# A change to a kernel

A Trainium2 kernel in Tile for eight cores. Each change is traced through the code before it is run; then its result is given, and at the end why.

## The inputs

From the reference program:

~~~python
kernel_name = 'mk_conv_preact_d2_conv_nchw256_c8e142'
~~~

The reference program's inputs, by name, type and shape, before any split over the cores:

~~~text
x: bfloat16 [8, 256, 96, 96]
L0_conv_w1: bfloat16 [256, 256]
L0_conv_b1: bfloat16 [256]
L0_conv_w2: bfloat16 [256, 256]
L0_conv_b2: bfloat16 [256]
L0_conv_w3: bfloat16 [256, 256]
L0_conv_b3: bfloat16 [256]
L0_conv_w_out: bfloat16 [256, 256]
L0_conv_temperature: bfloat16 [8, 1, 1]
L1_conv_Wq: bfloat16 [32, 256]
L1_conv_bq: bfloat16 [32]
L1_conv_Wk: bfloat16 [32, 256]
L1_conv_bk: bfloat16 [32]
L1_conv_Wv: bfloat16 [256, 256]
L1_conv_bv: bfloat16 [256]
~~~

## The kernel

This version passes the check below. Parts that the changes do not touch are left out, as marked.

~~~python
import math
import concourse.bass as bass
from concourse import mybir
from concourse.libnrt import PhysicalAddress, get_dma_mask_from_physical, logical_to_physical_core_id
from concourse.masks import make_block_diagonal, make_identity
AF = mybir.ActivationFunctionType
OP = mybir.AluOpType
AX = mybir.AxisListType
BF = mybir.dt.bfloat16
F32 = mybir.dt.float32
ET = mybir.EngineType
B, C, H, W = 8, 256, 96, 96
N = H * W
NC = 8
NS = N // NC
NT = NS // 128
NH = 2
QW = NS // 4
# ... lines 19 to 30 left out
class Plan:
# ... lines 32 to 35 left out
    def op(self, engine, us, fn, pri, need=(), out=None, take=None, free=(), also=(), lag=0.2, table=None):
        takes = list(also) + ([(take, out)] if take else [])
        for ring, key in takes:
            self.ring_of[key] = ring
        self.ops.append(dict(engine=engine, us=us, fn=fn, pri=pri, need=list(need), out=out, takes=takes, free=list(free), lag=lag, table=table))
    def emit(self):
        todo = sorted(range(len(self.ops)), key=lambda i: (self.ops[i]["pri"], i))
        at, idle, table, gone = {}, {}, None, []
        now = 0.0
        while todo:
# ... lines 46 to 64 left out
            if o["table"]:
                us += 1.28 if table != o["table"] else 0.0
                table = o["table"]
# ... lines 68 to 76 left out
def kernel(tc, ins, outs):
# ... lines 78 to 80 left out
    PE, ACT, DVE, POOL, SP = nc.tensor, nc.scalar, nc.vector, nc.gpsimd, nc.sync
# ... lines 82 to 84 left out
    def bc(ap, shape):
        return ap.to_broadcast(shape)
    const = tc.sbuf_pool(name="const", bufs=1)
    with const as cp:
        WO = cp.tile([128, 2, 256], BF, name="WO")
        WV = cp.tile([128, 2, 256], BF, name="WV")
        rows = cp.tile([1, 4 * 256 + 64 + 8], BF, name="rows")
# ... lines 92 to 98 left out
        def shift(b, ps, cc, sem):
            def turn(g):
                p = ps([128, 4, 256], BF)
                for i in range(4):
                    for ct in range(2):
                        PE.transpose(p[:H, i, ct * 128:(ct + 1) * 128], in_=xs[:, b, ct, (g + i) * W:(g + i + 1) * W], identity=ident[:])
                xT = cp.tile([H, 4, 256], BF, name="xT", tag="xT", bufs=2)
                DVE.tensor_copy(xT[:], p[:H])
                return xT
            snd = cp.tile([128, 8, XW], BF, name="snd", tag="snd", bufs=2)
            xT = turn(0)
            for g in range(0, RW, 4):
                nxt = turn(g + 4) if g + 4 < RW else None
                for ct in range(2):
# ... lines 113 to 116 left out
                    ACT.copy(dst.rearrange("p s m h -> p h s m"), f[:, :, H - 1::-1].rearrange("p h (s m) -> p h s m", s=8))
# ... lines 118 to 125 left out
        with psA as pa, sbA as sa:
# ... lines 127 to 133 left out
            X = sx_.tile([128, 2, H, W], BF, name="X")
# ... lines 135 to 138 left out
            def ld(r, eng):
                src = xb if eng is SP else xb2
                for j in range(2):
                    eng.dma_start(out=X[:, j, r[0]:r[1], :], in_=src[:, j, r[0]:r[1], :])
            ld(lo[0], SP)
            ld(hi[0], ACT)
            for nm, t in (("L0_conv_w1", W1), ("L0_conv_w2", W2), ("L0_conv_w3", W3)):
                SP.dma_start(out=t[:], in_=ins[nm].rearrange("(j p) c -> p j c", p=128))
            off = {}
            o = 0
            for nm in ("L0_conv_b1", "L0_conv_b2", "L0_conv_b3", "L1_conv_bv", "L1_conv_bq", "L1_conv_bk"):
                n = ins[nm].shape[0]
                ACT.dma_start(out=rows[0:1, o:o + n], in_=ins[nm].rearrange("(o n) -> o n", o=1))
                off[nm] = o
                o += n
            off["t"] = o
            ACT.dma_start(out=rows[0:1, o:o + 8], in_=ins["L0_conv_temperature"].rearrange("h a b -> (a b) h"))
# ... lines 156 to 163 left out
            for b in range(B):
                SP.dma_start(
                    out=xs[:, b],
                    in_=x[b].rearrange("(j c) h w -> c j (h w)", j=2)[:, :, bass.ds(pid_s * NS, NS)],
                )
            ident = cp.tile([128, 128], BF, name="ident")
            make_identity(nc, ident[:])
            nident = cp.tile([128, 128], BF, name="nident")
            DVE.tensor_scalar(nident[:], ident[:], -1.0, None, OP.mult)
            identf = sa.tile([128, 128], F32, name="identf")
            DVE.tensor_copy(identf[:], ident[:])
            ones = cp.tile([128, 128], BF, name="ones")
            DVE.memset(ones[:], 1.0)
            onesf = cp.tile([1, 1], F32, name="onesf")
            DVE.memset(onesf[:], 1.0)
            def tp(shape, dt=F32):
                return pa.tile(shape, dt, tag="tp", bufs=4, name="tp")
# ... lines 181 to 187 stand in the diff
                    for m in range(2):
                        PE.transpose(p[:, k, m * 128:(m + 1) * 128], in_=src[:, m, k * 128:(k + 1) * 128], identity=ident[:])
                ACT.copy(dst[:, :, o0:o0 + 256], p[:])
            psG = tc.psum_pool(name="psG", bufs=1)
# ... lines 192 to 199 left out
            EH = sx_.tile([128, 2, 2, 258], BF, name="EH")
            chunks = [(i, min(i + 6, 48)) for i in range(1, 48, 6)]
            views = {}
            def evenodd(ck):
                if ck < len(chunks):
# ... lines 205 to 208 left out
                    o_ = X[:, :, h0:h1]
                    for t, op in ((e[:, :, 0:nh], OP.add), (o_, OP.subtract)):
                        DVE.tensor_tensor(t[:, :, :, 1:96], X[:, :, h0:h1, 1:96], X[:, :, a0:a1:-1, 95:0:-1], op)
                        DVE.tensor_tensor(t[:, :, :, 0], X[:, :, h0:h1, 0], X[:, :, a0:a1:-1, 0], op)
                    views[ck] = (e[:, :, 0:nh].rearrange("p j h w -> p j (h w)"), o_.rearrange("p j h w -> p j (h w)"))
                elif ck == len(chunks):
                    for t, op in ((ez, OP.add), (oz, OP.subtract)):
                        for i, h in enumerate((0, 48)):
                            DVE.tensor_tensor(t[:, :, i, 1:96], X[:, :, h, 1:96], X[:, :, h, 95:0:-1], op)
                            DVE.tensor_tensor(t[:, :, i, 0:1], X[:, :, h, 0:1], X[:, :, h, 0:1], op)
                    views[ck] = (ez[:].rearrange("p j h w -> p j (h w)"), oz[:].rearrange("p j h w -> p j (h w)"))
            work = []
            for ck, (h0, h1) in enumerate(chunks):
# ... lines 222 to 226 left out
            def turn2(i):
                ck, two, _ = work[i]
                e, o_ = views[ck]
                p = tp([128, 2, 2, 256], BF)
                for q, (s0, sz) in enumerate(two):
                    for eo, src in enumerate((e, o_)):
                        for j in range(2):
                            PE.transpose(p[:sz, q, eo, j * 128:(j + 1) * 128], in_=src[:, j, s0:s0 + sz], identity=ident[:])
                EO = EOs[i % NEO]
                szm = max(sz for _, sz in two)
                cpy = DVE.tensor_copy if i % 2 else ACT.copy
                if all(sz == szm for _, sz in two):
                    cpy(EO[:szm, 0:len(two), :, 0:256], p[:szm, 0:len(two)])
                else:
                    for q, (_, sz) in enumerate(two):
                        cpy(EO[:sz, q, :, 0:256], p[:sz, q])
            def gram(i):
                ck, two, _ = work[i]
                EO = lt = EOs[i % NEO]
                if ck == len(chunks):
                    lt = EH
                    DVE.tensor_scalar(lt[:96, :, :, 0:256], EO[:96, :, :, 0:256], 0.5, None, OP.mult)
                for q, (_, n) in enumerate(two):
                    st, last = i == 0 and q == 0, i + 1 == len(work) and q + 1 == len(two)
                    l, r = lt[:, q], EO[:, q]
# ... lines 252 to 269 left out
            g8 = cp.tile([128, 128], F32, name="g8")
            make_block_diagonal(nc, g8[:], 8)
            bd32 = cp.tile([128, 128], F32, name="bd32")
            make_block_diagonal(nc, bd32[:], 32)
            negm = cp.tile([128, 128], F32, name="negm")
            DVE.tensor_scalar(negm[:], bd32[:], -1.0, 1e30, OP.add, OP.mult)
# ... lines 276 to 290 left out
            DVE.tensor_tensor(e0[:], e0[:], bd32[:], OP.mult)
# ... lines 292 to 297 left out
            DVE.tensor_scalar(ang[:, 0], ang[:, 1], -1.0, 32.0, OP.mult, OP.add)
            DVE.tensor_tensor(ang[:, 0], ang[:, 0], ang[:, 1], OP.min)
            DVE.tensor_scalar(ang[:, 0], ang[:, 0], -1.0, 8.0, OP.mult, OP.add)
            DVE.tensor_scalar(ang[:, 1], ang[:, 1], -1.0, 16.0, OP.mult, OP.add)
            ACT.activation(ang[:], ang[:], AF.Sin, scale=PI / 16)
            FC = sa.tile([128, 2, 128], BF, name="FC")
            DVE.scalar_tensor_tensor(FC[:], ang[:], 1.0 / 32, bc(bd32[:].rearrange("p (u d) -> p u d", u=1), [128, 2, 128]), OP.mult, OP.mult)
# ... lines 305 to 307 left out
            DVE.tensor_scalar(scr[:, 1], hcol[:], -1.0, 48.0, OP.mult, OP.add)
            ACT.activation(sc_h[:], scr[:], AF.Sin, scale=PI / 96)
            SEL = cp.tile([8, 4, H], BF, name="SEL")
# ... lines 311 to 318 left out
            for q in range(4):
                DVE.tensor_scalar(selt[:], sc_h[0:8, 1], r4f[:, q ^ 1:(q ^ 1) + 1], 1.0 if q % 2 else -1.0, OP.mult, OP.mult)
                DVE.scalar_tensor_tensor(SEL[:, q], sc_h[0:8, 0], r4f[:, q:q + 1], selt[:], OP.mult, OP.add)
# ... lines 322 to 324 left out
            pre = cp.tile([128, RW], F32, name="pre")
# ... lines 326 to 333 left out
            DVE.tensor_scalar(th[:, 0], dif[:], hp[:, 0:1], None, OP.add)
            DVE.scalar_tensor_tensor(th[:, 1], th[:, 0], -1.0, th[:, 0], OP.mult, OP.max)
            DVE.tensor_scalar(th[:, 1], th[:, 1], -1.0, 4608.0, OP.mult, OP.add)
# ... lines 337 to 344 left out
            CT = cp.tile([H, RW, H + 1], BF, name="CT")
            DVE.memset(CT[:, :, H:H + 1], 1.0)
            ACT.dma_start(out=CT[:, :, 0:H], in_=bass.AP(tensor=trd.tensor, offset=trd.offset, ap=[[1, H], [2 * H, RW], [1, H]]))
            cols_p = tp([128, 512])
            cols = cp.tile([128, 8], F32, name="cols")
# ... lines 350 to 373 stand in the diff
            junk = sa.tile([128, 128], F32, name="junk")
            dg = sa.tile([128, 4], F32, name="dg")
            DVE.tensor_copy(st[:, 0:1], G[0][:, 256:257])
            DVE.tensor_copy(st[:, 1:2], G[1][:, 128:129])
            for i, (g, col0) in enumerate(((0, 0), (2, 0), (1, 0), (3, 0))):
                DVE.scalar_tensor_tensor(junk[:], G[g][:, 0:128], 0.5, identf[:], OP.mult, OP.mult, accum_out=dg[:, i:i + 1])
            DVE.tensor_tensor(st[:, 2:3], dg[:, 0:1], dg[:, 1:2], OP.add)
            DVE.tensor_tensor(st[:, 3:4], dg[:, 2:3], dg[:, 3:4], OP.add)
# ... lines 382 to 385 left out
            ACT.copy(ur[:, 0], up[:, 0:256])
# ... lines 387 to 395 left out
            DVE.tensor_tensor(var[:], mom[:, 2:4], var[:], OP.subtract)
            DVE.tensor_scalar(var[:], var[:], 0.0, 1e-5, OP.max, OP.add)
# ... lines 398 to 401 left out
            DVE.scalar_tensor_tensor(dm[:], st[:, 0:2], 1.0 / N, mom[:, 0:2], OP.mult, OP.subtract)
            dmb = sa.tile([128, 2], BF, name="dmb")
            DVE.tensor_copy(dmb[:], dm[:])
            nm = sa.tile([128, 2, 2], BF, name="nm")
            DVE.tensor_scalar(nm[:, :, 0], mom[:, 0:2], -1.0, None, OP.mult)
            DVE.scalar_tensor_tensor(nm[:, :, 1], mom[:, 0:2], -1.0, nm[:, :, 0], OP.mult, OP.subtract)
# ... lines 408 to 411 left out
            ACT.copy(Qs[:, 0:256], G[2][:, 0:256])
            ACT.copy(Qs[:, 256:384], G[3][:, 0:128])
            SR = sa.tile([128, 2, 2, 256], BF, name="SR")
            for t, op in enumerate((OP.add, OP.subtract)):
# ... lines 416 to 418 left out
            for t in range(2):
                PE.transpose(srp[:, t], in_=SR[:, t, 0, 128:256], identity=ident[:])
            ACT.copy(SR[:, :, 1, 0:128], srp[:])
# ... lines 422 to 435 left out
            ACT.copy(T[:].rearrange("p a b -> p (a b)"), tp_[:])
            bp = tp([128, 512])
            for ct in range(2):
                for k in range(2):
                    PE.matmul(bp[:, ct:ct + 1], lhsT=WsT[:, k, ct * 128:(ct + 1) * 128], rhs=dmb[:, k:k + 1], start=k == 0, stop=k == 1)
            for k in range(2):
                PE.matmul(bp[:, 256:512], lhsT=bc(dmb[:, k:k + 1], [128, 128]), rhs=WsT[:, k, 256:512], start=k == 0, stop=k == 1)
            be1 = sa.tile([128, 2], F32, name="be1")
            DVE.tensor_tensor(be1[:], bp[:, 0:2], cols[:, 0:2], OP.add)
            be2 = sa.tile([128, 256], F32, name="be2")
            DVE.tensor_tensor(be2[:], bp[:, 256:512], b2b[:], OP.add)
# ... lines 447 to 449 left out
            for ct in range(2):
                for k in range(2):
                    PE.matmul(npp[:, ct:ct + 1], lhsT=prod[:, k, ct * 128:(ct + 1) * 128], rhs=ones[:, 0:1], start=k == 0, stop=k == 1)
            for k in range(2):
                PE.matmul(npp[:, 256:512], lhsT=ones[:], rhs=prod[:, k, 256:512], start=k == 0, stop=k == 1)
            nq = sa.tile([128, 2], F32, name="nq")
            DVE.tensor_tensor(nq[:], nbe1[:], be1[:], OP.mult)
            DVE.tensor_tensor(nq[:], nq[:], npp[:, 0:2], OP.add)
# ... lines 458 to 460 left out
            DVE.tensor_tensor(nk[:], nk[:], npp[:, 256:512], OP.add)
# ... lines 462 to 466 left out
            DVE.tensor_tensor(nq[:], nq[:], cols[:, 4:6], OP.mult)
# ... lines 468 to 470 left out
            qk = tp([128, 512])
# ... lines 472 to 475 left out
            for ct in range(2):
                sl = slice(ct * 128, (ct + 1) * 128)
                for k in range(2):
                    PE.matmul(qk[:, sl], lhsT=WsT[:, k, sl], rhs=T[:, k, sl], start=k == 0, stop=k == 1)
            for ct in range(2):
                sl = slice(ct * 128, (ct + 1) * 128)
                DVE.scalar_tensor_tensor(L[:, ct], be2[:, sl], nbe1[:, ct:ct + 1], qk[:, sl], OP.mult, OP.add)
                DVE.scalar_tensor_tensor(L[:, ct], L[:, ct], nq[:, ct:ct + 1], nk[:, sl], OP.mult, OP.mult)
                DVE.tensor_tensor(L[:, ct], L[:, ct], negm[:], OP.add)
            DVE.tensor_reduce(mx[:], L[:], AX.X, OP.max, negate=True)
            for ct in range(2):
                ACT.activation(L[:, ct], L[:, ct], AF.Exp, bias=mx[:, ct:ct + 1], accum_out=sm[:, ct:ct + 1])
# ... lines 488 to 494 left out
            ACT.copy(GT[:, :, 0], gp[:, :, 0])
            DVE.tensor_tensor(GT[:, :, 1], gp[:, :, 1], bc(e0[:].rearrange("p (u d) -> p u d", u=1), [128, 2, 128]), OP.add)
# ... lines 497 to 505 left out
            for q in range(4):
                sl = slice(q * 128, (q + 1) * 128)
                PE.matmul(c1p[:, q:q + 1], lhsT=GT[:, q // 2, q % 2], rhs=b3c[:, q // 2:q // 2 + 1], start=True, stop=False)
                for k in range(2):
                    for z in range(2):
                        PE.matmul(c1p[:, q:q + 1], lhsT=mineM[:, k, sl], rhs=nm[:, k, z:z + 1], start=False, stop=k == 1 and z == 1)
            DVE.tensor_copy(cf[:], c1p[:, 0:4])
            DVE.tensor_copy(mine[:, 1024:1028], cf[:])
            DVE.tensor_tensor(mine[:, 1028:1032], cf[:], mine[:, 1024:1028], OP.subtract)
            with tc.collective(replica_groups=GROUPS, shared_outs=[gath[:]], sems=1) as cc:
                inc = cc.remote_dma_broadcast_einops(gath[:], mine[:], remote_sem=cc.sems[0], repeat="R p f -> S p R f")
                cc.wait_inc(cc.sems[0], inc, acquire=[gath[:]])
            wtrans(WO, WOT, 0)
            wtrans(WV, WVT, 0)
            p = tp([128, 2, 64], BF)
# ... lines 521 to 529 stand in the diff
                        pass
            psS.__exit__(None, None, None)
            with tc.sbuf_pool(name="sbB", bufs=1) as sb, tc.psum_pool(name="psB", bufs=1) as pb:
                def big():
                    return pb.tile([128, 2, 512], F32, tag="big", bufs=2, name="big")
                def sml(shape, dt=F32):
                    return tp(shape, dt)
                def t_(name, shape, dt, bufs=2):
                    return sb.tile(shape, dt, name=name, tag=name, bufs=bufs)
                def hf(ap, h):
                    return ap[:, h * HF:(h + 1) * HF].rearrange("p (a n) -> p a n", a=2)
                stas = [sb.tile([128, 8, 4], F32, name=f"sta{i}") for i in range(4)]
                kxas = [sb.tile([128, 8, 128], BF, name=f"kxa{i}") for i in range(2)]
                lands = [nc.dram_tensor(f"land{i}", [128, 7 * NS], BF) for i in range(2 * B)]
                shared = [t[:] for t in (*stas, *kxas, xh)] + [t[:, :] for t in lands]
                plan = Plan({"big": 2, "sml": 4, "t": 2, "z": ZB, "x1T": 2, "snd": 2, "xT": 2, "tab": 2, "h": 1, "kxa": 2})
# ... lines 546 to 552 left out
                def shift_ops(b):
                    d = {}
                    pri = (b - 2) * 100
                    def turn(g):
                        def pe():
                            d["p", g] = p = sml([128, 4, 256], BF)
                            for i in range(4):
                                for ct in range(2):
                                    PE.transpose(p[:H, i, ct * 128:(ct + 1) * 128], in_=xs[:, b, ct, (g + i) * W:(g + i + 1) * W], identity=ident[:])
# ... lines 562 to 568 stand in the diff
                            if g == 0 and ct == 0:
                                d["snd"] = cp.tile([128, 8, XW], BF, name="snd", tag="snd", bufs=2)
                            d["f", g, ct] = f = sml([128, 4, 128])
                            for i in range(4):
                                PE.matmul(f[:, i, 0:H + 1], lhsT=d["xT", g][:, i, ct * 128:(ct + 1) * 128], rhs=CT[:, g + i], start=True, stop=True)
                        def act():
                            f = d["f", g, ct]
                            dst = d["snd"][:, :, ct * 144:(ct + 1) * 144].rearrange("p s (m h) -> p s m h", h=RW)[:, :, :, g:g + 4]
# ... lines 577 to 583 stand in the diff
                    def send():
                        sem = cc.sems[4 * B + b]
                        inc = cc.remote_dma_broadcast_einops(xh[:, b], d["snd"][:], remote_sem=sem, rearrange="R p S f -> S p R f")
                        cc.wait_inc(sem, inc, acquire=[xh[:, b]])
# ... lines 588 to 592 left out
                    op("POOL", 0.5, send, pri, need=[("hX", b, g, ct) for g in range(0, RW, 4) for ct in range(2)], out=("xh", b), lag=8.0, free=[("hS", b)])
                def sum_ops(b):
# ... lines 595 to 597 left out
                    x1 = xs[:, b]
                    have = [("xh", b)] if b >= EARLY else []
                    def c_pe():
                        d["cTp"] = sml([8, 128], BF)
                        PE.transpose(d["cTp"][:], in_=gath[:, b, 1024:1032], identity=ident[:])
                    def c_dve():
                        d["cT"] = t_("cT", [8, 128], BF)
                        DVE.tensor_copy(d["cT"][:], d["cTp"][:])
                    def tab_pe():
                        d["tbp"] = tbp = sml([128, 4, H])
                        for q in range(4):
                            for k in range(2):
                                PE.matmul(tbp[:, q], lhsT=gM[:, k, q * 128:(q + 1) * 128], rhs=xh[:, b, :, 288 + RW * k:288 + RW * (k + 1)], start=k == 0, stop=False)
                            PE.matmul(tbp[:, q], lhsT=d["cT"][:], rhs=SEL[:, q], start=False, stop=True)
                    def tab_dve():
                        d["tab"] = t_("tab", [128, 4, H], BF)
# ... lines 614 to 620 stand in the diff
                        def pe():
                            d["re", q, h] = re = big()
                            for a in range(2):
                                m0 = (2 * h + a) * 3
                                for k in range(2):
                                    rhs = xh[:, b, :, k * 144:(k + 1) * 144].rearrange("p r (m h) -> p m r h", h=RW)[:, m0:m0 + 3]
                                    PE.matmul(re[:, a, 0:QW], lhsT=gM[:, k, m * 128:(m + 1) * 128], rhs=rhs, start=k == 0, stop=False)
                                PE.matmul(re[:, a, 0:QW], lhsT=(ident if ri else nident)[:], rhs=bc(d["tab"][:, q:q + 1], [128, 3, H]), start=False, stop=True)
                        def act():
# ... lines 630 to 636 stand in the diff
                        def dve():
                            t = d["t", ct]
                            DVE.tensor_tensor(t[:, 0], t[:, 0], t[:, 1], OP.add)
                        op("DVE", 0.67, dve, pri, need=[("s", b, 2 * ct + r, h) for r in range(2) for h in range(2)], out=("a", b, ct))
                    def root():
                        d["z"] = z = t_("z", [128, 2, NS], BF, ZB)
                        for ct in range(2):
                            ACT.activation(z[:, ct], d["t", ct][:, 0], AF.Sqrt)
                    for ct in range(2):
# ... lines 646 to 648 left out
                        add(ct)
                    op("ACT", 2.1, root, pri, need=[("a", b, 0), ("a", b, 1)], out=("z", b), take="z", free=[("t", b, 0), ("t", b, 1)], table=3)
                    def wout(ct, h):
                        cs = slice(ct * 128, (ct + 1) * 128)
                        def pe():
                            d["y", ct, h] = y = big()
                            for a in range(2):
                                for k in range(2):
                                    c0 = h * HF + a * QW
                                    PE.matmul(y[:, a, 0:QW], lhsT=WOT[:, k, cs], rhs=d["z"][:, k, c0:c0 + QW], start=k == 0, stop=k == 1)
                        def dve():
                            if ct == 0 and h == 0:
# ... lines 661 to 667 stand in the diff
                            if ct == 0:
                                d["stm"] = t_("stm", [128, 4], F32)
                            sq = t_("sq", [128, NS], BF, 1)
                            ACT.activation(sq[:], x1[:, ct], AF.Square, accum_out=d["stm"][:, 2 + ct:3 + ct])
                        op("ACT", 1.15, act, pri, need=[("x1", b, ct, 0), ("x1", b, ct, 1)] + ([("ss", b, 0)] if ct else []), out=("ss", b, ct))
                    def sums():
                        DVE.tensor_tensor(d["stm"][:, 0:2], d["stp"][:, :, 0], d["stp"][:, :, 1], OP.add)
# ... lines 675 to 678 left out
                    op("DVE", 0.07, sums, pri, need=[("x1", b, 1, 1), ("ss", b, 0)], out=("sm", b))
# ... lines 680 to 684 left out
                    def turn(g):
                        def pe():
                            d["xp", g] = p = sml([128, 3, 256], BF)
                            for q in range(3):
                                n0 = g * 384 + q * 128
                                for ct in range(2):
                                    PE.transpose(p[:, q, ct * 128:(ct + 1) * 128], in_=x1[:, ct, n0:n0 + 128], identity=ident[:])
                        def dve():
# ... lines 693 to 699 stand in the diff
                        turn(g)
                    def gp_pe():
                        d["gp"] = gp = sml([128, 32])
                        PE.matmul(gp[:], lhsT=g8[:], rhs=d["sta"][:].rearrange("p r f -> p (r f)"), start=True, stop=True)
                    def gp_dve():
                        gp = d["gp"]
                        mom = t_("mom", [128, 4], F32)
                        DVE.tensor_reduce(mom[:], gp[:].rearrange("p (r f) -> p f r", f=4), AX.X, OP.add)
                        DVE.tensor_scalar(mom[:], mom[:], 1.0 / GN, None, OP.mult)
                        d["var"] = var = t_("var", [128, 2], F32)
                        DVE.tensor_tensor(var[:], mom[:, 0:2], mom[:, 0:2], OP.mult)
                        DVE.tensor_tensor(var[:], mom[:, 2:4], var[:], OP.subtract)
                        DVE.tensor_scalar(var[:], var[:], 0.0, 1e-5, OP.max, OP.add)
                        d["mom"] = mom
                    def std_act():
                        d["std"] = t_("std", [128, 2], F32)
                        ACT.activation(d["std"][:], d["var"][:], AF.Sqrt)
                    def nm_dve():
                        d["nmf"] = nmf = t_("nmf", [128, 2], F32)
                        DVE.tensor_scalar(nmf[:], d["mom"][:, 0:2], -1.0, None, OP.mult)
                        d["nm"] = nm = t_("nm", [128, 2, 2], BF)
                        DVE.tensor_copy(nm[:, :, 0], nmf[:])
                        DVE.tensor_tensor(nm[:, :, 1], nmf[:], nm[:, :, 0], OP.subtract)
# ... lines 723 to 729 stand in the diff
                    op("DVE", 0.8, gp_dve, pri, need=[("gp", b)], out=("var", b), free=[("gp", b)])
                    op("ACT", 0.2, std_act, pri, need=[("var", b)], out=("std", b), table=3)
                    op("DVE", 0.4, nm_dve, pri, need=[("var", b)], out=("nm", b))
# ... lines 733 to 782 stand in the diff
                        DVE.tensor_copy(ks[:], kx[:, 2])
                        d["kxm"] = kxm = t_("kxm", [128, 4, 32], BF)
                        for ct in range(2):
                            DVE.scalar_tensor_tensor(kxm[:, ct], ks[:], d["nmf"][:, ct:ct + 1], kx[:, ct], OP.mult, OP.add)
                        DVE.tensor_copy(kxm[:, 2], ks[:])
                        DVE.tensor_tensor(kxm[:, 3], ks[:], kxm[:, 2], OP.subtract)
                    def kx_send():
                        d["kxa"] = kxa = kxas[b % 2]
                        inc = cc.remote_dma_broadcast_einops(kxa[:], d["kxm"][:].rearrange("p a b -> p (a b)"), remote_sem=cc.sems[B + b], repeat="R p f -> S p R f")
                        cc.wait_inc(cc.sems[B + b], inc, acquire=[kxa[:]])
                    op("PE", 0.72, kx_pe, pri, need=[("k", b)] + [("xt", b, g) for g in range(3)], out=("kx", b), take="sml", free=[("x1T", b)])
                    op("DVE", 0.65, kx_dve, pri, need=[("kx", b)], out=("kxm", b), free=[("kx", b)])
                    op("POOL", 0.1, kx_send, pri, need=[("kxm", b)], out=("kxa", b), lag=LAG, take="kxa")
                    def kr_pe():
                        d["kr"] = kr = sml([128, 128])
                        for r in range(8):
# ... lines 799 to 826 stand in the diff
                            PE.matmul(ap_[:], lhsT=d["kg"][:, k].rearrange("p a b -> p (a b)"), rhs=WVT[:, k], start=k == 0, stop=False)
                        PE.matmul(ap_[:], lhsT=d["ksb"][:].rearrange("p a b -> p (a b)"), rhs=rows[0:1, off["L1_conv_bv"]:off["L1_conv_bv"] + 256], start=False, stop=True)
# ... lines 829 to 873 stand in the diff
                            sem, sent = cc.sems[2 * B + i], cc.sems[5 * B]
                            for arm in tc.SwitchCoreId([ET.Pool], n=256):
                                me = arm.logical % 8
# ... lines 877 to 882 left out
                                cc.remote_dma(
                                    lands[i][:, (me - 1) * NS:me * NS], x1[:, ct], remote_sem=sem, local_sem=sent,
# ... lines 885 to 889 left out
                            store(ob[:, 0:NS], x1[:, ct])
                            for r in range(0, 128, 16):
                                store(ob[r:r + 16, NS:N], lands[i][r:r + 16, :])
# ... lines 893 to 907 left out
~~~

## The check

Each version is built for the chip and then run in the instruction-level simulator with its race detector on. The run must end, and the outputs must be finite and agree with the reference within bounds. A version can fail by a data race, a semaphore race, a deadlock, NaN or inf, wrong values, a read of memory that it has not written, or a refusal by the build. The simulator fills memory that was never written with NaN and refuses most reads of bytes that still belong to an earlier tile. Tile gives a tile its slot at its first write; tiles of one tag take their slots in the order in which the code first writes them, while other ready work may be reordered; a deadlock over slots is found when the kernel is built.

## Change 1, to the kernel above

~~~diff
--- before.py
+++ after.py
@@ -181,7 +181,7 @@
             W12T = sa.tile([128, 2, 512], BF, name="W12T")
             WOT = cp.tile([128, 2, 256], BF, name="WOT")
             WVT = cp.tile([128, 2, 256], BF, name="WVT")
-            WQKT = cp.tile([128, 2, 160], BF, name="WQKT")
+            WQKT = cp.tile([128, 2, 64], BF, name="WQKT")
             def wtrans(src, dst, o0):
                 p = tp([128, 2, 256], BF)
                 for k in range(2):
@@ -350,24 +350,22 @@
             one1 = ones[0:1, 0:1]
             def col(dst, row_ap):
                 PE.matmul(dst, lhsT=row_ap, rhs=one1, start=True, stop=True)
-            rrow = sa.tile([1, 3, 4, 32], BF, name="rrow")
+            rrow = sa.tile([1, 2, 4, 32], BF, name="rrow")
             for j in range(2):
                 trow = rows[0:1, off["t"] + 4 * j:off["t"] + 4 * j + 4]
                 DVE.tensor_copy(rrow[:, j], bc(trow.rearrange("o (h u) -> o h u", u=1), [1, 4, 32]))
-            qrow = rows[0:1, off["L1_conv_bq"]:off["L1_conv_bq"] + 32]
-            DVE.tensor_copy(rrow[:, 2], bc(qrow.rearrange("o (u h) -> o u h", u=1), [1, 4, 32]))
             for j in range(2):
                 col(cols_p[:, j:j + 1], rows[0:1, off["L0_conv_b1"] + 128 * j:off["L0_conv_b1"] + 128 * j + 128])
                 col(cols_p[:, 2 + j:3 + j], rows[0:1, off["L0_conv_b3"] + 128 * j:off["L0_conv_b3"] + 128 * j + 128])
                 col(cols_p[:, 4 + j:5 + j], rrow[:, j].rearrange("o a b -> o (a b)"))
-            col(cols_p[:, 6:7], rrow[:, 2].rearrange("o a b -> o (a b)"))
-            PE.matmul(cols_p[:, 16:48], lhsT=ones[0:1, :], rhs=rows[0:1, off["L1_conv_bk"]:off["L1_conv_bk"] + 32], start=True, stop=True)
+            for i, nm in enumerate(("L1_conv_bq", "L1_conv_bk")):
+                PE.matmul(cols_p[:, 320 + 32 * i:352 + 32 * i], lhsT=ones[0:1, :], rhs=rows[0:1, off[nm]:off[nm] + 32], start=True, stop=True)
             PE.matmul(cols_p[:, 64:320], lhsT=ones[0:1, :], rhs=rows[0:1, off["L0_conv_b2"]:off["L0_conv_b2"] + 256], start=True, stop=True)
-            DVE.tensor_copy(cols[:, 0:7], cols_p[:, 0:7])
+            DVE.tensor_copy(cols[:, 0:6], cols_p[:, 0:6])
             b3c = sa.tile([128, 2], BF, name="b3c")
             DVE.tensor_copy(b3c[:], cols_p[:, 2:4])
-            bkb = cp.tile([128, 32], F32, name="bkb")
-            DVE.tensor_copy(bkb[:], cols_p[:, 16:48])
+            bqkb = cp.tile([128, 64], F32, name="bqkb")
+            DVE.tensor_copy(bqkb[:], cols_p[:, 320:384])
             b2b = sa.tile([128, 256], F32, name="b2b")
             DVE.tensor_copy(b2b[:], cols_p[:, 64:320])
             st = sa.tile([128, 4], F32, name="st")
@@ -521,9 +519,7 @@
             for k in range(2):
                 PE.transpose(p[:, k, 0:32], in_=WQ[:, k * 128:(k + 1) * 128], identity=ident[0:32, 0:32])
                 PE.transpose(p[:, k, 32:64], in_=WK[:, k * 128:(k + 1) * 128], identity=ident[0:32, 0:32])
-            for k in range(2):
-                ACT.copy(WQKT[:, k, 0:128].rearrange("p (u d) -> p u d", u=4), bc(p[:, k, 0:32].rearrange("p (u d) -> p u d", u=1), [128, 4, 32]))
-            ACT.copy(WQKT[:, :, 128:160], p[:, :, 32:64])
+            ACT.copy(WQKT[:], p[:])
             with tc.collective(replica_groups=GROUPS, shared_outs=[xh[:]], sems=EARLY, stream="x") as ccx:
                 for b in range(EARLY):
                     for _ in shift(b, lambda sh, dt: pS.tile(sh, dt, tag="sh", bufs=4, name="sh"), ccx, ccx.sems[b]):
@@ -562,7 +558,7 @@
                         def dve():
                             d["xT", g] = xT = cp.tile([H, 4, 256], BF, name="xT", tag="xT", bufs=2)
                             DVE.tensor_copy(xT[:], d["p", g][:H])
-                        op("PE", 0.5, pe, pri, out=("hT", b, g), take="sml")
+                        op("PE", 0.54, pe, pri, out=("hT", b, g), take="sml")
                         op("DVE", 0.6, dve, pri, need=[("hT", b, g)], out=("hC", b, g), take="xT", free=[("hT", b, g)])
                     def mul(g, ct):
                         def pe():
@@ -577,7 +573,7 @@
                             ACT.copy(dst.rearrange("p s m h -> p h s m"), f[:, :, H - 1::-1].rearrange("p h (s m) -> p h s m", s=8))
                         def dve():
                             rowsums(d["snd"], d["f", g, ct], ct, g)
-                        op("PE", 0.35, pe, pri, need=[("hC", b, g)], out=("hM", b, g, ct), take="sml", free=[("hC", b, g)] if ct else [],
+                        op("PE", 0.21, pe, pri, need=[("hC", b, g)], out=("hM", b, g, ct), take="sml", free=[("hC", b, g)] if ct else [],
                            also=[("snd", ("hS", b))] if g == 0 and ct == 0 else [])
                         op("ACT", 0.37, act, pri, need=[("hM", b, g, ct)], out=("hE", b, g, ct))
                         op("DVE", 0.07, dve, pri, need=[("hM", b, g, ct), ("hE", b, g, ct)], out=("hX", b, g, ct), free=[("hM", b, g, ct)])
@@ -614,7 +610,7 @@
                         DVE.tensor_copy(d["tab"][:], d["tbp"][:])
                     op("PE", 0.1, c_pe, pri, need=have, out=("c", b), take="sml", also=[("tab", ("tab", b))])
                     op("DVE", 0.13, c_dve, pri, need=[("c", b)], out=("cT", b), free=[("c", b)])
-                    op("PE", 0.6, tab_pe, pri, need=[("cT", b)], out=("tb", b), take="sml")
+                    op("PE", 0.64, tab_pe, pri, need=[("cT", b)], out=("tb", b), take="sml")
                     op("DVE", 0.47, tab_dve, pri, need=[("tb", b)], out=("tab", b), free=[("tb", b)])
                     def unit(ct, ri, h):
                         q, m = 2 * ct + ri, 2 * ct + 1 - ri
@@ -630,7 +626,7 @@
                             if ri == 0 and h == 0:
                                 d["t", ct] = t_("t", [128, 2, NS], BF, 2)
                             ACT.activation(hf(d["t", ct][:, ri], h), d["re", q, h][:, :, 0:QW], AF.Square)
-                        op("PE", 0.75, pe, pri, need=[("tab", b)], out=("u", b, q, h), take="big", free=[("tab", b)] if q == 3 and h == 1 else [])
+                        op("PE", 0.89, pe, pri, need=[("tab", b)], out=("u", b, q, h), take="big", free=[("tab", b)] if q == 3 and h == 1 else [])
                         op("ACT", 0.54, act, pri, need=[("u", b, q, h)] + ([("s", b, 2 * ct, 0)] if ri or h else []), out=("s", b, q, h), free=[("u", b, q, h)],
                            also=[("t", ("t", b, ct))] if ri == 0 and h == 0 else [])
                     def add(ct):
@@ -661,7 +657,7 @@
                                 d["stp"] = t_("stp", [128, 2, NH], F32)
                             x1h = hf(x1[:, ct], h)
                             DVE.scalar_tensor_tensor(x1h, d["y", ct, h][:, :, 0:QW], 1.0, x1h, OP.mult, OP.add, accum_out=d["stp"][:, ct, h:h + 1])
-                        op("PE", 0.5, pe, pri, need=[("z", b)], out=("y", b, ct, h), take="big", free=[("z", b)] if ct and h else [])
+                        op("PE", 0.59, pe, pri, need=[("z", b)], out=("y", b, ct, h), take="big", free=[("z", b)] if ct and h else [])
                         op("DVE", 0.67, dve, pri, need=[("y", b, ct, h)] + ([("x1", b, 0, 0)] if ct or h else []), out=("x1", b, ct, h), free=[("y", b, ct, h)])
                     def squares(ct):
                         def act():
@@ -693,7 +689,7 @@
                             if g == 0:
                                 d["x1T"] = t_("x1T", [128, NT, 256], BF, 2)
                             DVE.tensor_copy(d["x1T"][:, g * 3:g * 3 + 3], d["xp", g][:])
-                        op("PE", 0.36, pe, pri + 5, need=[("x1", b, c, h) for c in range(2) for h in range(g // 2 + 1)], out=("xp", b, g), take="sml")
+                        op("PE", 0.4, pe, pri + 5, need=[("x1", b, c, h) for c in range(2) for h in range(g // 2 + 1)], out=("xp", b, g), take="sml")
                         op("DVE", 0.47, dve, pri + 5, need=[("xp", b, g)] + ([("xt", b, g - 1)] if g else []), out=("xt", b, g), free=[("xp", b, g)],
                            also=[("x1T", ("x1T", b))] if g == 0 else [])
                     for g in range(3):
@@ -723,7 +719,7 @@
                     def ws_dve():
                         d["sc"] = t_("sc", [128, 2], F32, 3)
                         DVE.reciprocal(d["sc"][:], d["std"][:])
-                        d["Ws"] = Ws = t_("Ws", [128, 2, 160], BF)
+                        d["Ws"] = Ws = t_("Ws", [128, 2, 64], BF)
                         for k in range(2):
                             DVE.tensor_scalar(Ws[:, k], WQKT[:, k], d["sc"][:, k:k + 1], None, OP.mult)
                     op("PE", 0.06, gp_pe, pri, need=[("sta", b)], out=("gp", b), take="sml")
@@ -733,50 +729,39 @@
                     op("DVE", 0.45, ws_dve, pri, need=[("std", b), ("nm", b)], out=("Ws", b))
                     def bp_pe():
                         d["bp"] = bp = sml([128, 64])
-                        Ws, nm = d["Ws"], d["nm"]
                         for k in range(2):
                             for z in range(2):
-                                PE.matmul(bp[:, 0:1], lhsT=Ws[:, k, 0:128], rhs=nm[:, k, z:z + 1], start=k == 0 and z == 0, stop=k == 1 and z == 1)
-                        for k in range(2):
-                            for z in range(2):
-                                PE.matmul(bp[:, 32:64], lhsT=bc(nm[:, k, z:z + 1], [128, 128]), rhs=Ws[:, k, 128:160], start=k == 0 and z == 0, stop=k == 1 and z == 1)
+                                PE.matmul(bp[:], lhsT=bc(d["nm"][:, k, z:z + 1], [128, 128]), rhs=d["Ws"][:, k], start=k == 0 and z == 0, stop=k == 1 and z == 1)
                     def bp_dve():
-                        d["bq"] = bq = t_("bq", [128, 1], F32)
-                        DVE.tensor_tensor(bq[:], d["bp"][:, 0:1], cols[:, 6:7], OP.add)
-                        d["bk"] = bk = t_("bk", [128, 1, 32], F32)
-                        DVE.tensor_tensor(bk[:, 0], d["bp"][:, 32:64], bkb[:], OP.add)
-                    op("PE", 0.25, bp_pe, pri, need=[("Ws", b), ("nm", b)], out=("bp", b), take="sml")
-                    op("DVE", 0.2, bp_dve, pri, need=[("bp", b)], out=("bq", b), free=[("bp", b)])
-                    def k_pe():
-                        d["kp"] = kp = sml([128, NT, 32])
-                        for n in range(NT):
-                            for k in range(2):
-                                PE.matmul(kp[:, n], lhsT=x1[:, k, n * 128:(n + 1) * 128], rhs=d["Ws"][:, k, 128:160], start=k == 0, stop=k == 1)
-                    def k_dve():
-                        d["h"] = h = t_("h", [128, NT, 32], F32, 1)
-                        DVE.tensor_tensor(h[:], d["kp"][:], bc(d["bk"][:], [128, NT, 32]), OP.add)
-                    def q_pe():
-                        d["qp"] = qp = sml([128, QW])
-                        for j in range(4):
-                            for k in range(2):
-                                PE.matmul(qp[32 * j:32 * j + 32, :], lhsT=d["Ws"][:, k, 0:32], rhs=x1[:, k, j * QW:(j + 1) * QW], start=k == 0, stop=k == 1)
-                    def soft_k():
-                        d["kT"] = kT = t_("kT", [128, NT, 32], BF)
-                        ACT.activation(kT[:], d["h"][:], AF.Softplus)
-                    def soft_q():
-                        d["q"] = q_ = t_("q", [128, QW], BF, 3)
-                        ACT.activation(q_[:], d["qp"][:], AF.Softplus, bias=d["bq"][:, 0:1])
-                    op("PE", 0.5, k_pe, pri, need=[("Ws", b)], out=("kp", b), take="sml")
-                    op("DVE", 0.37, k_dve, pri, need=[("kp", b), ("bq", b)], out=("h", b), take="h", free=[("kp", b)])
-                    op("PE", 0.95, q_pe, pri, need=[("Ws", b)], out=("qp", b), take="sml")
-                    op("ACT", 0.35, soft_k, pri, need=[("h", b)], out=("k", b), free=[("h", b)], table=24)
-                    op("ACT", 0.35, soft_q, pri, need=[("qp", b), ("bq", b)], out=("q", b), free=[("qp", b)], table=24)
+                        d["bqk"] = bqk = t_("bqk", [128, 1, 64], F32)
+                        DVE.tensor_tensor(bqk[:, 0], d["bp"][:], bqkb[:], OP.add)
+                    op("PE", 0.15, bp_pe, pri, need=[("Ws", b), ("nm", b)], out=("bp", b), take="sml")
+                    op("DVE", 0.1, bp_dve, pri, need=[("bp", b)], out=("bqk", b), free=[("bp", b)])
+                    def qk(g, n0, n1):
+                        def pe():
+                            d["kp", g] = kp = sml([128, n1 - n0, 64])
+                            for n in range(n0, n1):
+                                for k in range(2):
+                                    PE.matmul(kp[:, n - n0], lhsT=x1[:, k, n * 128:(n + 1) * 128], rhs=d["Ws"][:, k], start=k == 0, stop=k == 1)
+                        def dve():
+                            if g == 0:
+                                d["h"] = t_("h", [128, NT, 64], F32, 1)
+                            DVE.tensor_tensor(d["h"][:, n0:n1], d["kp", g][:], bc(d["bqk"][:], [128, n1 - n0, 64]), OP.add)
+                        op("PE", 0.034 * 2 * (n1 - n0), pe, pri, need=[("Ws", b)], out=("kp", b, g), take="sml")
+                        op("DVE", 0.42 - 0.06 * g, dve, pri, need=[("kp", b, g), ("bqk", b)] + ([("h", b, 0)] if g else []), out=("h", b, g), free=[("kp", b, g)],
+                           also=[] if g else [("h", ("h", b))])
+                    qk(0, 0, 5)
+                    qk(1, 5, 9)
+                    def soft():
+                        d["qk"] = t_("qk", [128, NT, 64], BF, 3)
+                        ACT.activation(d["qk"][:], d["h"][:], AF.Softplus)
+                    op("ACT", 0.65, soft, pri, need=[("h", b, 0), ("h", b, 1)], out=("k", b), free=[("h", b)], table=24)
                     def kx_pe():
                         d["kx"] = kx = sml([128, 3, 32])
                         for g in range(3):
                             for n in range(NT):
                                 lt = ones[:] if g == 2 else d["x1T"][:, n, g * 128:(g + 1) * 128]
-                                PE.matmul(kx[:, g], lhsT=lt, rhs=d["kT"][:, n], start=n == 0, stop=n == NT - 1)
+                                PE.matmul(kx[:, g], lhsT=lt, rhs=d["qk"][:, n, 32:64], start=n == 0, stop=n == NT - 1)
                     def kx_dve():
                         kx = d["kx"]
                         ks = t_("ks", [128, 32], F32)
@@ -799,28 +784,19 @@
                             PE.matmul(kr[:], lhsT=ident[:], rhs=d["kxa"][:, r], start=r == 0, stop=r == 7)
                     def kr_dve():
                         kr = d["kr"]
+                        d["kse"] = kse = t_("kse", [128, 1, 32], F32)
+                        DVE.tensor_scalar(kse[:, 0], kr[:, 96:128], 1e-6, None, OP.add)
+                        DVE.tensor_tensor(kse[:, 0], kse[:, 0], kr[:, 64:96], OP.add)
                         ksl = t_("ksl", [1, 1, 32], F32)
                         DVE.tensor_copy(ksl[:, 0], kr[0:1, 96:128])
-                        d["kse"] = kse = t_("kse", [1, 4, 32], F32)
-                        DVE.tensor_tensor(kse[:], bc(ksl[:], [1, 4, 32]), bc(kr[0:1, 64:96].rearrange("p (u d) -> p u d", u=1), [1, 4, 32]), OP.add)
                         d["ksb"] = ksb = t_("ksb", [1, 4, 32], BF)
-                        DVE.tensor_copy(ksb[:], kse[:])
+                        DVE.tensor_tensor(ksb[:], bc(ksl[:], [1, 4, 32]), bc(kr[0:1, 64:96].rearrange("p (u d) -> p u d", u=1), [1, 4, 32]), OP.add)
                         d["kg"] = kg = t_("kg", [128, 2, 4, 32], BF)
                         for ct in range(2):
                             src = kr[:, ct * 32:(ct + 1) * 32].rearrange("p (u d) -> p u d", u=1)
                             DVE.tensor_scalar(kg[:, ct], bc(src, [128, 4, 32]), d["sc"][:, ct:ct + 1], None, OP.mult)
-                    op("PE", 0.5, kr_pe, pri, need=[("kxa", b)], out=("kr", b), take="sml", free=[("kxa", b)])
-                    op("DVE", 0.95, kr_dve, pri, need=[("kr", b)], out=("kg", b), free=[("kr", b)])
-                    def kc_pe():
-                        d["kc"] = kc = sml([128, 1])
-                        PE.matmul(kc[:], lhsT=d["kse"][:].rearrange("p a b -> p (a b)"), rhs=onesf[:], start=True, stop=True)
-                    def kc_dve():
-                        kcs = t_("kcs", [128, 1], F32)
-                        DVE.tensor_scalar(kcs[:], d["kc"][:], 1e-6, None, OP.add)
-                        m4 = bd32[:].rearrange("p (j d) -> p j d", d=32)[:, :, 0]
-                        d["kcb"] = kcb = t_("kcb", [128, 4, 2], BF)
-                        DVE.tensor_scalar(kcb[:, :, 0], m4, kcs[:, 0:1], None, OP.mult)
-                        DVE.scalar_tensor_tensor(kcb[:, :, 1], m4, kcs[:, 0:1], kcb[:, :, 0], OP.mult, OP.subtract)
+                    op("PE", 0.53, kr_pe, pri, need=[("kxa", b)], out=("kr", b), take="sml", free=[("kxa", b)])
+                    op("DVE", 1.05, kr_dve, pri, need=[("kr", b)], out=("kg", b), free=[("kr", b)])
                     def at_pe():
                         d["ap"] = ap_ = sml([128, 256])
                         for k in range(2):
@@ -829,45 +805,40 @@
                     def at_act():
                         d["at4"] = at4 = t_("at4", [128, 256], BF)
                         ACT.copy(at4[:], d["ap"][:])
-                    op("PE", 0.1, kc_pe, pri, need=[("kg", b)], out=("kc", b), take="sml")
-                    op("DVE", 0.4, kc_dve, pri, need=[("kc", b)], out=("kcb", b), free=[("kc", b)])
                     op("PE", 0.4, at_pe, pri, need=[("kg", b)], out=("ap", b), take="sml")
                     op("ACT", 0.26, at_act, pri, need=[("ap", b)], out=("at", b), free=[("ap", b)])
-                    def dn_pe():
-                        d["dn"] = dn = sml([96, 12, 2])
-                        for o_ in range(3):
-                            PE.matmul(
-                                dn[:, 4 * o_:4 * o_ + 4].rearrange("p a b -> p (a b)"), lhsT=d["q"][:, o_ * 96:(o_ + 1) * 96],
-                                rhs=d["kcb"][:].rearrange("p a b -> p (a b)"), start=True, stop=True)
                     def dn_dve():
-                        rd = t_("rd", [96, 12], F32)
-                        DVE.tensor_reduce(rd[:], d["dn"][:], AX.X, OP.add)
+                        q = d["qk"][:, :, 0:32]
+                        w = t_("w", [128, NT, 32], F32, 1)
+                        DVE.tensor_tensor(w[:], q, bc(d["kse"][:], [128, NT, 32]), OP.mult)
+                        rd = t_("rd", [128, NT, 1], F32)
+                        DVE.tensor_reduce(rd[:, :, 0], w[:], AX.X, OP.add)
                         DVE.reciprocal(rd[:], rd[:])
-                        d["rb"] = rb = t_("rb", [96, 12], BF)
-                        DVE.tensor_copy(rb[:], rd[:])
-                    def rp_pe():
-                        d["rp"] = rp = sml([128, QW])
-                        for j in range(4):
-                            for o_ in range(3):
-                                PE.matmul(rp[32 * j:32 * j + 32, o_ * 96:(o_ + 1) * 96], lhsT=bc(d["rb"][:, 4 * o_ + j:4 * o_ + j + 1], [96, 32]), rhs=ident[0:96, 0:96], start=True, stop=True)
-                    def rp_dve():
-                        d["qn"] = qn = t_("qn", [128, QW], BF)
-                        DVE.tensor_tensor(qn[:], d["q"][:], d["rp"][:], OP.mult)
-                    op("PE", 0.1, dn_pe, pri, need=[("kcb", b), ("q", b)], out=("dn", b), take="sml")
-                    op("DVE", 0.4, dn_dve, pri, need=[("dn", b)], out=("rb", b), free=[("dn", b)])
-                    op("PE", 0.5, rp_pe, pri, need=[("rb", b)], out=("rp", b), take="sml")
-                    op("DVE", 0.37, rp_dve, pri, need=[("rp", b)], out=("qn", b), free=[("rp", b)])
+                        d["qn"] = qn = t_("qn", [128, NT, 32], BF)
+                        DVE.tensor_tensor(qn[:], q, bc(rd[:], [128, NT, 32]), OP.mult)
+                    def qt_pe():
+                        d["qp"] = qp = sml([128, 3, 128], BF)
+                        for i, n in enumerate((0, 4, 5)):
+                            PE.transpose(qp[:, i], in_=d["qn"][:, n:n + 4].rearrange("p n d -> p (n d)"), identity=ident[:])
+                    def qt_act():
+                        d["qT"] = qT = t_("qT", [128, 3, 128], BF)
+                        ACT.copy(qT[:], d["qp"][:])
+                    op("DVE", 1.25, dn_dve, pri, need=[("kg", b)], out=("qn", b))
+                    op("PE", 0.2, qt_pe, pri, need=[("qn", b)], out=("qp", b), take="sml")
+                    op("ACT", 0.4, qt_act, pri, need=[("qp", b)], out=("qT", b), free=[("qp", b)])
                     def fin(ct, h):
+                        n0, n1 = (0, 5) if h == 0 else (5, 9)
                         def pe():
                             d["fo", ct, h] = f = big()
-                            for a in range(2):
-                                j = 2 * h + a
-                                PE.matmul(f[:, a, 0:QW], lhsT=d["at4"][32 * j:32 * j + 32, ct * 128:(ct + 1) * 128], rhs=d["qn"][32 * j:32 * j + 32, :], start=True, stop=True)
+                            for n in range(n0, n1):
+                                i, j = (n // 4, n % 4) if n < 8 else (2, 3)
+                                fb = f[:].rearrange("p a n -> p (a n)")[:, (n - n0) * 128:(n - n0 + 1) * 128]
+                                PE.matmul(fb, lhsT=d["at4"][32 * j:32 * j + 32, ct * 128:(ct + 1) * 128], rhs=d["qT"][32 * j:32 * j + 32, i], start=True, stop=True)
                         def dve():
-                            x1h = hf(x1[:, ct], h)
-                            DVE.tensor_tensor(x1h, d["fo", ct, h][:, :, 0:QW], x1h, OP.add)
-                        op("PE", 0.27, pe, pri, need=[("at", b), ("qn", b)], out=("f", b, ct, h), take="big")
-                        op("DVE", 0.67, dve, pri, need=[("f", b, ct, h)], out=("o", b, ct, h), free=[("f", b, ct, h)])
+                            x1h = x1[:, ct, n0 * 128:n1 * 128]
+                            DVE.tensor_tensor(x1h, d["fo", ct, h][:].rearrange("p a n -> p (a n)")[:, 0:(n1 - n0) * 128], x1h, OP.add)
+                        op("PE", 0.067 * (n1 - n0), pe, pri, need=[("at", b), ("qT", b)], out=("f", b, ct, h), take="big")
+                        op("DVE", 0.06 + 0.134 * (n1 - n0), dve, pri, need=[("f", b, ct, h)], out=("o", b, ct, h), free=[("f", b, ct, h)])
                     def deliver(ct):
                         i = 2 * b + ct
                         def send():
~~~

### Trace

1. Hunks in order.
 - `WQKT` shrinks to `[128, 2, 64]`.
 - `rrow` loses row 2. `cols_p` columns 320:384 now take both biases, and `bqkb` replaces `bkb`.
 - `WQKT` is filled by one copy.
 - Several hunks alter only cost estimates for `op("PE", ...)`.
 - `Ws` becomes `[128, 2, 64]`.
 - `bp`, `bqk`, `kp`, `h` and `qk` replace the separate q and k paths. `h` is now taken with `also`.
 - `kse` becomes `[128, 1, 32]`, and the `kc`/`kcb` operations go.
 - `dn`, `rp` and `rb` are replaced by a DVE chain, then `qt_pe` and `qt_act`.
 - `fin` splits by blocks of 128 positions into a `big` tile instead of by quarters of 288.

2. Constants. N = 9216, NS = 1152, NT = 9 and QW = 288. `big()` is `[128, 2, 512]` F32, 4096 bytes per partition, two banks of 2 KiB. Each `sml` tile must fit one bank.

3. Is `cols_p` overwritten? The tile is 512 F32. Columns 0:6, 64:320 and 320:384 are disjoint. The loop writes 320:352 (bq) and 352:384 (bk), each with `start=True, stop=True`, so no open group is disturbed by another bit clear. `DVE.tensor_copy(cols[:, 0:6], cols_p[:, 0:6])` reads six written columns: 0–1, 2–3 and 4–5. Column 6 had its only printed reader in the removed `bp_dve`. `nm` as a loop name is rebound later by `nm = sa.tile(...)` before the matrix uses it, and `off[nm]` is a string key at this point.

4. Is `WQKT` fully written? `p` is `[128, 2, 64]`; for each k the transposes write 0:32 and 32:64. `ACT.copy(WQKT[:], p[:])` therefore moves written values only, q in 0:32 and k in 32:64. A ScalarE read of a bf16 PSUM tile is legal.

5. `bp_pe`: the four matmuls for (k, z) = (0,0), (0,1), (1,0), (1,1) form one group over 64 columns. The lhsT is `nm` broadcast to 128 columns, so every partition receives the same bias row. `bqk = bp + bqkb` has one PSUM operand. Order q, k matches `Ws`. This holds.

6. `qk`. Trip g = 0: `kp` `[128, 5, 64]`, 1280 bytes, one bank. Trip g = 1: `[128, 4, 64]`, 1024 bytes. Each n opens and closes its group before the next, so bit clearing costs nothing to finished columns. `h` is created under g = 0; the g = 1 operation needs `("h", b, 0)`, so `d["h"]` exists. The two halves cover 0:5 and 5:9, and `soft` needs both. The ring key `("h", b)` is taken once by `also` and freed once by `soft`, with depth 1 equal to the tag's single slot. No stuck ring appears in these lines.

7. `kx_pe` reads `d["qk"][:, n, 32:64]`, the k half, `[128, 32]`, as `kT` was. Its need `("k", b)` is still the output of `soft`.

8. `kr_dve`: are all 128 partitions of `kr[:, 64:128]` the key sum? `kx[:, 2]` comes from `lt = ones[:]`, so every row is equal, and `kxm[:, 2]` and `kxm[:, 3]` hold the rounded sum and its remainder. `kse` = column 96:128 + 1e-6, plus 64:96, is the sum on each partition; each instruction takes one PSUM input. `ksb` adds `ksl` in SBUF to one PSUM slice, also legal. `at_pe` still reads `kg` and `ksb`, both written here. The removed `("kc")` and `("kcb")` keys had readers only in removed operations.

9. `dn_dve`: `w` = q · kse over `[128, 9, 32]`, reduced over the last axis into F32 `[128, 9]`, reciprocal, then multiplied back. `bc(rd[:], [128, NT, 32])` broadcasts the size-1 axis. The need `("kg", b)` follows the `kx` chain, which follows `soft`, so `d["qk"]` is present. The denominator is the earlier one, with 1e-6 added per key feature.

10. `qt_pe`: transposes start at n = 0, 4, 5, each `[128, 4·32]` to 128 rows. Row 32j+d of slot i holds feature d of block n+j. Slot 0 is blocks 0–3, slot 1 is 4–7, slot 2 is 5–8. `fin` takes block 8 as `(2, 3)`, and 5+3 = 8. Blocks 4..7 use slot 1 with j = 0..3. The index is right. `qp` is 768 bytes.

11. `fin`, first trip h = 0, n = 0..4. The output is column block `n * 128`: n = 0..3 lie at bytes 0, 512, 1024, 1536 of bank 0, and n = 4 at byte 2048, bank 1. No matmul crosses a bank. For h = 1, n = 5..8 fill bank 0. The DVE sums take 640 and 512 columns, which matches x1's 0:640 and 640:1152. Values agree.

12. Do those matmuls share a bank from different parts of the array? The operands are `d["at4"][32 * j:32 * j + 32, ...]` and `d["qT"][32 * j:32 * j + 32, i]`, K = 32 at start partition 32j. The row tile follows the operands' start partition. For n = 0, 1, 2, 3 the row tiles are 0, 32, 64, 96, and all four write bank 0 of one `f`, all 128 partitions, 128 F32 columns each. The previous code wrote `f[:, a, 0:QW]`: the two row tiles of a call went to banks a = 0 and a = 1. That separation is gone.

13. Does anything order them? The four matmuls are issued consecutively on PE. The Trainium skill's "TensorE: Matmul & The Clock Gate" says matmuls in different row groups run concurrently, starting about 4 ns apart. Its "PSUM — Partial Sum Buffer" page says two TensorE writes from different row tiles of one tiling mode into one bank × quadrant collide, with the error seen from four F32 columns up, and that software must keep them apart. Tile gives two TensorE instructions of one tensor queue order only, which does not suffice across row tiles. Disjoint columns do not help, since the conflict is per bank and quadrant. No wait stands between n = 0 and n = 1.

14. The last trip repeats this: h = 1 has j = 1, 2, 3, 3 in bank 0. Blocks 7 and 8 share a row tile, but 5, 6 and 7 do not. Every batch and both ct values meet it.

15. Other row-restricted matmuls in the changed code: `ones[0:1, :]` sits at row 0 only, and the `WQ`/`WK` transposes both start at row 0. None puts two row tiles in one bank.

16. SBUF growth is small: `qk`, `h` and `w` add a few KiB while `q`, `kT`, `rb` and others go; the total cannot be formed from the printed lines.

17. Weighing: indices, written bytes and ring keys close. One fault stands, and it is present in the emitted PE order whatever the schedule of other engines: four row tiles writing one PSUM bank with no ordering. Forecast: the race check reports a PSUM bank conflict between TensorE writes in `fin`. The residual doubt is whether the check models row-tile concurrency.

Verdict before the run: it fails with a data race (chance of passing: 12 in 100).

### Result

The version failed with a data race.

~~~text
concourse.bass_interp.WorkerRaceCondition: Worker process crashed during simulation: 2 (exit code 1), 3 (exit code 1), 4 (exit code 1), 6 (exit code 1), 7 (exit code 1), 8 (exit code 1)
Worker 2 raised bass_rust.PsumBankConflict: PSUM bank conflict (core 1): PE WRITE(big_2169) and the earlier PE WRITE(big_2169) both use PSUM bank 6, partitions 0-31, and nothing orders them: the earlier instruction is PE instruction #2285 and engine PE is only synchronized with PE instructions through #2259. PSUM collision: two Tensor Engine matmuls from different row tiles (stationary operands at SBUF partitions 0 and 32, tiling mode 32x128) write the same PSUM bank quadrant (partitions 0-127 and 0-127) without ordering. The PE array runs different row tiles of one tiling mode concurrently; o [cut]
Prior Instruction I-2170 :  PE Matmult wait:S[Activation_88]>=119 out=[dt.float32@big_2169_set:[[1024, 128], [1, 128]]] in=[dt.bfloat16@qT_2160_set:[[384, 32], [1, 128]], dt.bfloat16@at4_2129_set:[[256, 32], [1, 128]]] start_tensor_calc=True stop_tensor_calc=True tile_size=(32, 128) tile_position=(0, 0) ldweights=False  layer=timed_kernel
Current Instruction I-2171 :  PE Matmult out=[dt.float32@big_2169_set+128:[[1024, 128], [1, 128]]] in=[dt.bfloat16@qT_2160_set+12288:[[384, 32], [1, 128]], dt.bfloat16@at4_2129_set+8192:[[256, 32], [1, 128]]] start_tensor_calc=True stop_tensor_calc=True tile_size=(32, 128) tile_position=(32, 0) ldweights=False  layer=timed_kernel
Prior Instruction Traceback:
File "kernel.py", line 878, in kernel
plan.emit()
File "kernel.py", line 73, in emit
o["fn"]()
File "kernel.py", line 836, in pe
PE.matmul(fb, lhsT=d["at4"][32 * j:32 * j + 32, ct * 128:(ct + 1) * 128], rhs=d["qT"][32 * j:32 * j + 32, i], start=True, stop=True)
Cur
~~~

## Trying a fix

Steps 12 to 14 found this fault. Instructions I-2170 and I-2171 write `big_2169` at offsets 0 and 128, both in bank 6, from row tiles 0 and 32. Each bank of `f` must be written from one row tile, so `qt_pe` has to place the blocks of one `fin` call on the same partitions.

~~~diff
--- before.py
+++ after.py
@@ -818,9 +818,9 @@
                         DVE.tensor_tensor(qn[:], q, bc(rd[:], [128, NT, 32]), OP.mult)
                     def qt_pe():
-                        d["qp"] = qp = sml([128, 3, 128], BF)
-                        for i, n in enumerate((0, 4, 5)):
+                        d["qp"] = qp = sml([128, 6, 128], BF)
+                        for i, n in enumerate(range(6)):
                             PE.transpose(qp[:, i], in_=d["qn"][:, n:n + 4].rearrange("p n d -> p (n d)"), identity=ident[:])
                     def qt_act():
-                        d["qT"] = qT = t_("qT", [128, 3, 128], BF)
+                        d["qT"] = qT = t_("qT", [128, 6, 128], BF)
                         ACT.copy(qT[:], d["qp"][:])
                     op("DVE", 1.25, dn_dve, pri, need=[("kg", b)], out=("qn", b))
@@ -832,5 +832,5 @@
                             d["fo", ct, h] = f = big()
                             for n in range(n0, n1):
-                                i, j = (n // 4, n % 4) if n < 8 else (2, 3)
+                                i, j = (n, 0) if h == 0 else (n - 3, 3)
                                 fb = f[:].rearrange("p a n -> p (a n)")[:, (n - n0) * 128:(n - n0 + 1) * 128]
                                 PE.matmul(fb, lhsT=d["at4"][32 * j:32 * j + 32, ct * 128:(ct + 1) * 128], rhs=d["qT"][32 * j:32 * j + 32, i], start=True, stop=True)
~~~

Slot i holds blocks i to i+3. Blocks 0 to 4 are read from slots 0 to 4 at row 0, and blocks 5 to 8 from slots 2 to 5 at row 96, so each `f` has one row tile. `qp` takes 1536 bytes, within one bank. `qT` grows by 768 bytes in each of two slots, against an unprinted SBUF total. A fault hidden behind the first, in values or slot order, is the other risk. Chance of passing: 82 in 100.

The patched version passed the check.

The run confirms the race is gone and that the larger `qT` fits and gives right values; it was not run on a chip. The patch cures the fault. All matmuls of one `fin` call now use one row tile, and six transposes stand where three stood; the estimates 0.2 and 0.4 of `qt_pe` and `qt_act` are left unchanged. "has to place the blocks of one `fin` call on the same partitions" asks too much: block 4 has its own bank, and a real wait would also serve.

## Why change 1 failed

The rule that decides is in the Trainium skill's PSUM page: different row tiles of one tiling mode may not write one bank × quadrant at once, disjoint columns included. Queue order does not prevent this. In the passing kernel `f[:, a, 0:QW]` gave each row tile of a call its own bank. A chip has the hazard too: that page records error 1004 for such writes from four columns up.

The trace in hindsight. The forecast was right, and by the real cause; steps 12 and 13 decided it.

Step 15 rested on the left-out declarations of `WQ` and `WK` for their start row, and step 16 formed no total. The result settles the doubt in step 17: the check does model row tiles running concurrently. The patched version keeps the order of the blocks in `f` and in `x1`, and changes which slot of `qT` serves blocks 1 to 8 and which rows of `qT` and `at4` serve blocks 1, 2, 3, 5 and 6.

To carry over. When a change regroups matmuls that take slices of fewer than 128 rows of their operands, list for each PSUM bank the start partitions of the operands writing it. Two different row tiles of one tiling mode in one bank × quadrant need separate banks or quadrants, a move onto one row tile, or a real wait or an explicit drain, even at disjoint columns.
